# Causal attention, selective scan and ternary feed-forward block with layer norms

A Trainium2 kernel in raw Bass, and a series of changes to it. Each change is traced through the code, then its result is given.

The kernel runs five hand-synchronised instruction streams over fixed SBUF and PSUM buffers, and semaphores order every hand-over between engines. The tensor engine projects `qkv` in eight tiles while the scalar and vector engines prepare the convolution, `delta` and the first of the ternary weights `wq` and the pool engine starts on the scores; a causal softmax over four positions comes after. A selective scan follows, with 16 states for each of two channel halves: the tensor engine spreads the B and C rows, the vector engine scans, the pool engine multiplies by C and the tensor engine sums in `p_y`. The gated result is added to `x1`, normalised into `x2`, rounded to integers with `MAGIC`, and sent through a quantised feed-forward pipeline of eight token tiles. Double-buffered slots `k` and counts such as `s_scan`, `s_cs` and `s_hq` keep the loops apart.

## The inputs

The reference program's inputs, by name, type and shape:

~~~text
x: float32 [4, 256, 256]
ctx_1024: float32 [4, 256, 128]
L0_attn_weight_qkv: float32 [768, 256]
L0_attn_weight_out: float32 [256, 256]
L0_xattn_in_proj_w: float32 [256, 128]
L0_xattn_conv_w: float32 [256, 4]
L0_xattn_conv_b: float32 [256]
L0_xattn_x_proj_w: float32 [40, 256]
L0_xattn_dt_proj_w: float32 [256, 8]
L0_xattn_dt_proj_b: float32 [256]
L0_xattn_A_log: float32 [256, 16]
L0_xattn_D: float32 [256]
L0_ffn_w_gate: float32 [1024, 256]
L0_ffn_w_up: float32 [1024, 256]
L0_ffn_w_down: float32 [256, 1024]
~~~

## The kernel

This version passes the check below.

~~~python
import concourse.bass as bass
from concourse import mybir
from contextlib import ExitStack
ALU = mybir.AluOpType
ACT = mybir.ActivationFunctionType
AX = mybir.AxisListType
F32 = mybir.dt.float32
BF16 = mybir.dt.bfloat16
P = 128
L, N, E = 4, 256, 256
H, DH = 16, 16
B, S, DM = 4, 256, 128
DI, DS, DC, DR = 256, 16, 4, 8
FI = 1024
T = L * N
NT = T // P
HALF = DI // P
BT = B * S
BANK = 512
ATT_SCALE = DH ** -0.5
LN_EPS = 1e-5
Q_EPS = 1e-5
MAGIC = 1.5 * 2.0 ** 23
MASKED = -1e30
NPAR = DC + 3 + DS
BC = 2 * DS
PARTS = 3
def build(nc, xt, x, wqkv, wo, ctxt, inp, par, xproj, dtproj, wgate, wup, wdown, out):
    with ExitStack() as ctx:
        def sb(name, shape, dt=F32):
            return ctx.enter_context(nc.sbuf_tensor(name, shape, dt))
        def psum(name, shape, dt=F32):
            return ctx.enter_context(nc.psum_tensor(name, shape, dt))
        def sem(name):
            return ctx.enter_context(nc.semaphore(name))
        ident = sb("ident", [P, P])
        ident_bf = sb("ident_bf", [P, P], BF16)
        ones = sb("ones", [P, P])
        pick = sb("pick", [PARTS * BC, BC])
        sel = sb("sel", [PARTS * BC, BC, P], BF16)
        magic = sb("magic", [P, 1])
        mhalf = sb("mhalf", [P, NT])
        spare = sb("spare", [P, 2])
        d_diag = sb("d_diag", [P, HALF, P])
        x_sb = sb("x_sb", [P, NT, E])
        xt_sb = sb("xt_sb", [P, 2, T])
        wqkv_sb = sb("wqkv_sb", [P, 2, 3 * E])
        wo_sb = sb("wo_sb", [P, 2, E])
        ctx_sb = sb("ctx_sb", [DM, BT])
        inp_sb = sb("inp_sb", [DM, DI])
        par_sb = sb("par_sb", [P, HALF, NPAR])
        xproj_sb = sb("xproj_sb", [P, HALF, PARTS * BC + DR])
        dtproj_sb = sb("dtproj_sb", [DR, DI])
        wraw = sb("wraw", [P, 3, 2048])
        wq = sb("wq", [P, 3, 2048], BF16)
        qkv = sb("qkv", [P, NT, 3 * E])
        sc = sb("sc", [P, L, L, 2 * H])
        mx = sb("mx", [P, L, 2 * H])
        den = sb("den", [P, L, 2 * H])
        ot_sb = sb("ot_sb", [P, 2, T])
        x1 = sb("x1", [P, NT, E])
        u = sb("u", [P, HALF, BT])
        delta = sb("delta", [P, HALF, BT])
        du = sb("du", [P, HALF, BT])
        a_neg = sb("a_neg", [P, HALF, DS])
        dt_lo = sb("dt_lo", [DR, BT])
        mid = sb("mid", [PARTS * BC, BT], BF16)
        bc3 = sb("bc3", [PARTS * BC, BT], BF16)
        decay = sb("decay", [P, 2, B, S])
        state = sb("state", [P, 2, BT])
        c_rep = sb("c_rep", [P, 2, BT])
        cs = sb("cs", [P, 2, BT])
        y = sb("y", [P, HALF, BT])
        bn = sb("bn", [P, NT, 6])
        mv = sb("mv", [P, NT, 2])
        vv = sb("vv", [P, NT])
        rstd = sb("rstd", [P, NT])
        wsum = sb("wsum", [P, 3])
        wscale = sb("wscale", [P, 3])
        thr = sb("thr", [P, 3])
        nthr = sb("nthr", [P, 3])
        xmax = sb("xmax", [P, NT])
        xs = sb("xs", [P, NT])
        xr = sb("xr", [P, NT])
        gscale = sb("gscale", [P, 2 * NT])
        uscale = sb("uscale", [P, NT])
        uscale127 = sb("uscale127", [P, NT])
        hmax = sb("hmax", [P, 2])
        hs = sb("hs", [P, 2])
        hr = sb("hr", [P, 2])
        hr2 = sb("hr2", [P, 2])
        oscale = sb("oscale", [P, NT])
        prod = [a[:].rearrange("p k (l w) -> p (k l) w", l=2) for a in (state, cs)]
        o_sb = y[:].rearrange("p h (l w) -> p (h l) w", l=2)
        rest = ctx_sb[0:PARTS * BC, :]
        conv = delta
        soft = y
        qflat = qkv[:].rearrange("p t w -> p (t w)")
        sz = qflat[:, 0:2048].rearrange("p (t e) -> p t e", e=E)
        xq = qflat[:, 2048:3072].bitcast(BF16).rearrange("p (t e) -> p t e", e=E)
        xqt = qflat[:, 3072:4096].bitcast(BF16).rearrange("p (e t) -> p e t", e=2)
        hq = qflat[:, 4096:5120].bitcast(BF16).rearrange("p (k o) -> p k o", k=2)
        hqt = qflat[:, 5120:6144].bitcast(BF16).rearrange("p (k j t) -> p k j t", k=2, j=8)
        x2 = x_sb
        xqf = ot_sb[:].rearrange("p h t -> p (h t)").rearrange("p (t e) -> p t e", e=E)
        gate = c_rep
        hid = cs
        qf = state
        fin = decay[:].rearrange("p a b s -> p a (b s)")
        p_y = psum("p_y", [P, 2 * BANK])
        p_b = [psum("p_b0", [P, 2 * BANK]), psum("p_b1", [P, 2 * BANK])]
        p_c = psum("p_c", [P, 2 * BANK])
        s_inp, s_ctx0, s_ctx1, s_par, s_proj, s_xt, s_wqkv, s_x, s_wo = map(sem, ["s_inp", "s_ctx0", "s_ctx1", "s_par", "s_proj", "s_xt", "s_wqkv", "s_x", "s_wo"])
        s_wraw = [sem(f"s_wraw{i}") for i in range(3)]
        s_out = [sem("s_out0"), sem("s_out1")]
        s_const = sem("s_const")
        s_sel = sem("s_sel")
        s_masked = sem("s_masked")
        s_dve = sem("s_dve")
        s_act = sem("s_act")
        s_pool = sem("s_pool")
        s_xin = sem("s_xin")
        s_conv = sem("s_conv")
        s_u = sem("s_u")
        s_qkv = sem("s_qkv")
        s_qkv_sb = sem("s_qkv_sb")
        s_xdbl = sem("s_xdbl")
        s_dtlo = sem("s_dtlo")
        s_high = sem("s_high")
        s_bc = sem("s_bc")
        s_dt0 = sem("s_dt0")
        s_dt1 = sem("s_dt1")
        s_soft = sem("s_soft")
        s_wabs = sem("s_wabs")
        s_x2 = sem("s_x2")
        s_gscale = sem("s_gscale")
        s_wscale = sem("s_wscale")
        s_ffn = sem("s_ffn")
        s_os = sem("s_os")
        s_bn = sem("s_bn")
        s_wtot = sem("s_wtot")
        s_wq = sem("s_wq")
        s_qk = sem("s_qk")
        s_qkr = sem("s_qkr")
        s_sub = sem("s_sub")
        s_exp = sem("s_exp")
        s_prob = sem("s_prob")
        s_pv = sem("s_pv")
        s_abs = sem("s_abs")
        s_pv3 = sem("s_pv3")
        s_tap = sem("s_tap")
        s_relu = sem("s_relu")
        s_rest = sem("s_rest")
        s_du = sem("s_du")
        s_brep, s_crep, s_dbu, s_decay, s_scan, s_csb, s_cs, s_sum = map(
            sem, ["s_brep", "s_crep", "s_dbu", "s_decay", "s_scan", "s_csb", "s_cs", "s_sum"])
        s_zero = sem("s_zero")
        s_y = sem("s_y")
        s_ddiag = sem("s_ddiag")
        s_ot = sem("s_ot")
        s_ot_sb = sem("s_ot_sb")
        s_oproj = sem("s_oproj")
        s_res1 = sem("s_res1")
        s_var = sem("s_var")
        s_rstd = sem("s_rstd")
        s_x1 = sem("s_x1")
        s_sz = sem("s_sz")
        s_yz = sem("s_yz")
        s_yt = sem("s_yt")
        s_xr = sem("s_xr")
        s_xqf = sem("s_xqf")
        s_xq = sem("s_xq")
        s_xqtp = sem("s_xqtp")
        s_xqt = sem("s_xqt")
        s_gu, s_gate, s_hid, s_hr, s_qf, s_hq, s_hqtp, s_hqt, s_down, s_res3, s_var3, s_rstd3, s_fin = map(
            sem, ["s_gu", "s_gate", "s_hid", "s_hr", "s_qf", "s_hq", "s_hqtp", "s_hqt", "s_down", "s_res3",
                  "s_var3", "s_rstd3", "s_fin"])
        block = ctx.enter_context(nc.Block())
        def cols(c):
            return slice(c * BANK, (c + 1) * BANK)
        def pv(engine, dst, l, m):
            return engine.tensor_tensor(
                dst.rearrange("p (h q d) -> p h q d", h=2, d=DH),
                qkv[:, 2 * m:2 * m + 2, 2 * E:].rearrange("p h (q d) -> p h q d", d=DH),
                sc[:, l, m, :].rearrange("p (h q) -> p h q", h=2).unsqueeze(3).to_broadcast([P, 2, H, DH]), ALU.mult)
        @block.sync
        def _(sp):
            sp.dma_start(inp_sb[:], inp).then_inc(s_inp, 16)
            for c in range(2):
                sp.dma_start(ctx_sb[:, cols(c)], ctxt[:, cols(c)]).then_inc((s_ctx0, s_ctx1)[c], 16)
            sp.dma_start(par_sb[:], par).then_inc(s_par, 16)
            sp.dma_start(xt_sb[:], xt).then_inc(s_xt, 16)
            sp.dma_start(wqkv_sb[:], wqkv).then_inc(s_wqkv, 16)
            sp.dma_start(xproj_sb[:], xproj).then_inc(s_proj, 16)
            sp.dma_start(dtproj_sb[:], dtproj).then_inc(s_proj, 16)
            for i, w in enumerate((wgate, wup, wdown)):
                sp.dma_start(wraw[:, i, :], w).then_inc(s_wraw[i], 16)
            sp.dma_start(wo_sb[:], wo).then_inc(s_wo, 16)
            sp.dma_start(x_sb[:], x).then_inc(s_x, 16)
            with sp.Fori(0, NT // 2) as pair:
                for k in range(2):
                    t = pair * 2 + k
                    sp.wait_ge(s_fin, t + 1)
                    sp.dma_start(out[:, bass.ds(t, 1), :], fin[:, k:k + 1, 0:E]).then_inc(s_out[k], 16)
            for k in range(2):
                sp.wait_ge(s_out[k], 16 * NT // 2)
        @block.tensor
        def _(pe):
            pe.wait_ge(s_inp, 16)
            for h in range(HALF):
                for c in range(2):
                    if h == 0:
                        pe.wait_ge((s_ctx0, s_ctx1)[c], 16)
                    mm = pe.matmul((p_y, p_b[0])[h][:, cols(c)], inp_sb[:, h * P:(h + 1) * P], ctx_sb[:, cols(c)],
                                   start=True, stop=True)
                mm.then_inc(s_xin, 1)
            def qkv_tile(t):
                if t >= 2:
                    pe.wait_ge(s_qkv_sb, t - 1)
                for lo, hi in ((0, BANK), (BANK, 3 * E)):
                    for e in range(2):
                        mm = pe.matmul((p_b[1], p_c)[t % 2][:, lo:hi], xt_sb[:, e, t * P:(t + 1) * P],
                                       wqkv_sb[:, e, lo:hi], start=(e == 0), stop=(e == 1))
                mm.then_inc(s_qkv, 1)
            pe.wait_ge(s_xt, 16)
            pe.wait_ge(s_wqkv, 16)
            for t in range(3):
                qkv_tile(t)
            pe.wait_ge(s_proj, 32)
            pe.wait_ge(s_u, 2)
            for c in range(2):
                for h in range(HALF):
                    mm = pe.matmul(p_b[0][0:PARTS * BC + DR, cols(c)], xproj_sb[:, h, :], u[:, h, cols(c)],
                                   start=(h == 0), stop=(h == 1))
            mm.then_inc(s_xdbl, 1)
            qkv_tile(3)
            pe.wait_ge(s_const, 4)
            pe.wait_ge(s_wabs, 3)
            pe.matmul(p_y[:, 0:3], ones[:], wsum[:], start=True, stop=True).then_inc(s_wtot, 1)
            pe.wait_ge(s_dtlo, 1)
            for h in range(HALF):
                if h == 0:
                    pe.wait_ge(s_wscale, 1)
                else:
                    pe.wait_ge(s_rest, 1)
                for c in range(2):
                    mm = pe.matmul((p_y, p_b[0])[h][:, cols(c)], dtproj_sb[:, h * P:(h + 1) * P], dt_lo[:, cols(c)],
                                   start=True, stop=True)
                mm.then_inc((s_dt0, s_dt1)[h], 1)
            for t in range(4, NT):
                qkv_tile(t)
            def rep(dst, row, c):
                return pe.matmul(dst[:, cols(c)], sel[:, bass.ds(row, 1), :], bc3[:, cols(c)], start=True, stop=True)
            def b_row(i, r, k, c, first=False):
                if not first:
                    pe.wait_ge(s_scan, i * 2 - 3 + c)
                rep(p_b[k], r, c).then_inc(s_brep, 1)
            def c_row(i, r, first=False):
                if not first:
                    pe.wait_ge(s_csb, i)
                rep(p_c, DS + r, 0)
                rep(p_c, DS + r, 1).then_inc(s_crep, 1)
            def d_u(h, c):
                pe.matmul(p_y[:, cols(c)], d_diag[:, h, :], u[:, h, cols(c)], start=True, stop=False)
            def sum_state(i, k, c, stop=False):
                pe.wait_ge(s_cs, i * 2 + c + 1)
                pe.matmul(p_y[:, cols(c)], ident[:], cs[:, k, cols(c)], start=False, stop=stop).then_inc(s_sum, 1)
            pe.wait_ge(s_qkv_sb, NT)
            pe.wait_ge(s_relu, 2)
            pe.wait_ge(s_wo, 16)
            for g in range(2):
                pe.wait_ge(s_pv, g + 1)
                if g == 1:
                    pe.wait_ge(s_ot_sb, 1)
                for tt in range(4):
                    for e in range(2):
                        t = g * 4 + tt
                        mm = pe.transpose(p_c[:, e * BANK + tt * P:e * BANK + (tt + 1) * P],
                                          o_sb[:, t // 2, (t % 2) * E + e * P:(t % 2) * E + (e + 1) * P], ident[:])
                mm.then_inc(s_ot, 1)
                pe.wait_ge(s_ot_sb, g + 1)
                for tt in range(4):
                    for e in range(2):
                        mm = pe.matmul((p_y, p_b[1])[g][:, tt * E:(tt + 1) * E],
                                       ot_sb[:, e, (g * 4 + tt) * P:(g * 4 + tt + 1) * P], wo_sb[:, e, :],
                                       start=(e == 0), stop=(e == 1))
                mm.then_inc(s_oproj, 1)
                if g == 0:
                    pe.wait_ge(s_sel, 1)
                    pe.wait_ge(s_bc, 2)
                    for c in range(2):
                        b_row(0, 0, 0, c, first=True)
            c_row(0, 0, first=True)
            pe.wait_ge(s_res1, 2)
            pe.wait_ge(s_ddiag, 1)
            for c in range(2):
                b_row(1, 1, 1, c, first=True)
            c_row(1, 1)
            for c in range(2):
                d_u(0, c)
            for c in range(2):
                b_row(2, 2, 0, c)
            c_row(2, 2)
            def row(i, r, k, stop=False, start=None):
                for c in range(2):
                    b_row(i, r, k, c)
                    if start is not None:
                        pe.wait_ge(s_y, c + 1)
                        d_u(start, c)
                    sum_state(i - 3, 1 - k, c, stop=stop)
                c_row(i, r)
            row(3, 3, 1)
            with pe.Fori(0, (DS - 4) // 2) as pair:
                for k in range(2):
                    row(pair * 2 + 4 + k, pair * 2 + 4 + k, k)
            for r in range(4):
                row(DS + r, r, r % 2, stop=(r == 2), start=(1 if r == 3 else None))
            with pe.Fori(0, (DS - 4) // 2) as pair:
                for k in range(2):
                    row(pair * 2 + DS + 4 + k, pair * 2 + 4 + k, k)
            for i in range(2 * DS - 3, 2 * DS):
                for c in range(2):
                    sum_state(i, i % 2, c, stop=(i == 2 * DS - 1))
            pe.wait_ge(s_scan, 4 * DS)
            for g in range(2):
                pe.wait_ge(s_yz, g + 1)
                for tt in range(4):
                    b, c = g * 2 + tt // 2, tt % 2
                    for h in range(HALF):
                        mm = pe.transpose(p_b[g][:, tt * E + h * P:tt * E + (h + 1) * P],
                                          y[:, h, b * S + c * P:b * S + (c + 1) * P], ident[:])
                mm.then_inc(s_yt, 1)
            pe.wait_ge(s_csb, 2 * DS)
            for g in range(2):
                pe.wait_ge(s_xq, g + 1)
                dst = p_c[:, cols(g)].bitcast(BF16)
                for e in range(2):
                    for tt in range(4):
                        mm = pe.transpose(dst[:, (e * 4 + tt) * P:(e * 4 + tt + 1) * P],
                                          xq[:, g * 4 + tt, e * P:(e + 1) * P], ident_bf[:])
                mm.then_inc(s_xqtp, 1)
            def gate_up(t, first=False):
                for c in range(2):
                    if not first:
                        pe.wait_ge(s_hid, 2 * t + c - 1)
                    for i, dst in ((0, p_y), (1, p_b[0])):
                        w = wq[:, i, :].rearrange("p (e o) -> p e o", e=2)
                        for e in range(2):
                            mm = pe.matmul(dst[:, cols(c)], xqt[:, e, bass.ds(t * P, P)], w[:, e, cols(c)],
                                           start=(e == 0), stop=(e == 1))
                    mm.then_inc(s_gu, 1)
            wd = wq[:, 2, :].rearrange("p (k o) -> p k o", k=8)
            def turn_down(t, k, first=False):
                pe.wait_ge(s_hq, t + 1)
                dst = p_b[1][:, cols(k)].bitcast(BF16)
                for j in range(8):
                    mm = pe.transpose(dst[:, j * P:(j + 1) * P], hq[:, k, j * P:(j + 1) * P], ident_bf[:])
                mm.then_inc(s_hqtp, 1)
                pe.wait_ge(s_hqt, t + 1)
                if not first:
                    pe.wait_ge(s_res3, t - 1)
                for j in range(8):
                    mm = pe.matmul(p_c[:, k * BANK:k * BANK + E], hqt[:, k, j, :], wd[:, j, :],
                                   start=(j == 0), stop=(j == 7))
                mm.then_inc(s_down, 1)
            pe.wait_ge(s_wq, 3)
            pe.wait_ge(s_xqt, 1)
            pe.wait_ge(s_x2, 1)
            gate_up(0, first=True)
            gate_up(1)
            pe.wait_ge(s_xqt, 2)
            for t in range(2):
                gate_up(t + 2)
                turn_down(t, t, first=True)
            with pe.Fori(0, (NT - 4) // 2) as pair:
                for k in range(2):
                    t = pair * 2 + 2 + k
                    gate_up(t + 2)
                    turn_down(t, k)
            for t in range(NT - 2, NT):
                turn_down(t, t % 2)
        @block.scalar
        def _(act):
            n_act = [0]
            def link(ins):
                n_act[0] += 1
                ins.then_inc(s_act, 1)
                act.wait_ge(s_act, n_act[0])
            def qkv_out(t):
                act.wait_ge(s_qkv, t + 1)
                act.activation(qkv[:, t, :], (p_b[1], p_c)[t % 2][:, 0:3 * E], ACT.Copy).then_inc(s_qkv_sb, 1)
            act.wait_ge(s_par, 16)
            for h in range(HALF):
                act.wait_ge(s_xin, h + 1)
                act.activation(conv[:, h, :], (p_y, p_b[0])[h][:], ACT.Identity, scale=par_sb[:, h, DC - 1:DC],
                               bias=par_sb[:, h, DC:DC + 1]).then_inc(s_tap, 1)
            for h in range(HALF):
                act.wait_ge(s_conv, h + 1)
                act.activation(u[:, h, :], conv[:, h, :], ACT.Silu).then_inc(s_u, 1)
                if h == 0:
                    qkv_out(0)
            link(act.activation(a_neg[:], par_sb[:, :, DC + 3:], ACT.Exp))
            qkv_out(1)
            qkv_out(2)
            act.wait_ge(s_xdbl, 1)
            act.activation(dt_lo[:], p_b[0][PARTS * BC:PARTS * BC + DR, :], ACT.Copy).then_inc(s_dtlo, 1)
            act.activation(bc3[:], p_b[0][0:PARTS * BC, :], ACT.Copy).then_inc(s_high, 1)
            qkv_out(3)
            for h in range(HALF):
                act.wait_ge((s_dt0, s_dt1)[h], 1)
                act.activation(soft[:, h, :], (p_y, p_b[0])[h][:], ACT.Abs,
                               bias=par_sb[:, h, DC + 1:DC + 2]).then_inc(s_abs, 1)
                act.wait_ge(s_abs, h + 1)
                act.activation(soft[:, h, :], soft[:, h, :], ACT.Exp, scale=-1.0).then_inc(s_act, 1)
                n_act[0] += 1
                qkv_out(4 + h)
            act.wait_ge(s_act, n_act[0])
            for h in range(HALF):
                act.activation(soft[:, h, :], soft[:, h, :], ACT.Ln, bias=1.0).then_inc(s_soft, 1)
            qkv_out(6)
            link(act.activation(a_neg[:], a_neg[:], ACT.Copy, scale=-1.0))
            qkv_out(7)
            act.wait_ge(s_sub, 1)
            act.activation(sc[:], sc[:], ACT.Exp, scale=ATT_SCALE).then_inc(s_exp, 1)
            for g in range(2):
                act.wait_ge(s_ot, g + 1)
                act.activation(ot_sb[:, :, g * BANK:(g + 1) * BANK], p_c[:].rearrange("p (e t) -> p e t", e=2),
                               ACT.Copy).then_inc(s_ot_sb, 1)
            act.wait_ge(s_zero, 1)
            act.wait_ge(s_du, 2)
            def decays(h, i, n, k, first=False):
                if not first:
                    act.wait_ge(s_scan, i * 2 - 2)
                act.activation(decay[:, k, :, 1:S], delta[:, h, :].rearrange("p (b s) -> p b s", b=B)[:, :, 1:S],
                               ACT.Exp, scale=a_neg[:, h, bass.ds(n, 1)]).then_inc(s_decay, 1)
            def c_out(i, k, first=False):
                if not first:
                    act.wait_ge(s_cs, i * 2 - 2)
                act.wait_ge(s_crep, i + 1)
                act.activation(c_rep[:, k, :], p_c[:], ACT.Copy).then_inc(s_csb, 1)
            for k in range(2):
                decays(0, k, k, k, first=True)
                c_out(k, k, first=True)
            with act.Fori(0, (DS - 2) // 2) as pair:
                for k in range(2):
                    decays(0, pair * 2 + 2 + k, pair * 2 + 2 + k, k)
                    c_out(pair * 2 + 2 + k, k)
            for k in range(2):
                decays(1, DS + k, k, k)
                c_out(DS + k, k)
            for c in range(2):
                act.wait_ge(s_sum, 2 * DS - 1 + c)
                act.activation(y[:, 0, cols(c)], p_y[:, cols(c)], ACT.Copy).then_inc(s_y, 1)
            with act.Fori(0, (DS - 2) // 2) as pair:
                for k in range(2):
                    decays(1, pair * 2 + DS + 2 + k, pair * 2 + 2 + k, k)
                    c_out(pair * 2 + DS + 2 + k, k)
            act.wait_ge(s_x1, 1)
            act.activation(sz, x1[:], ACT.Silu).then_inc(s_sz, 1)
            for g in range(2):
                act.wait_ge(s_xr, g + 1)
                for t in range(4 * g, 4 * g + 4):
                    ins = act.activation(xqf[:, t, :], x2[:, t, :], ACT.Identity, scale=xr[:, t:t + 1], bias=magic[:])
                ins.then_inc(s_xqf, 1)
            for g in range(2):
                act.wait_ge(s_xqtp, g + 1)
                act.activation(xqt[:, :, g * BANK:(g + 1) * BANK],
                               p_c[:, cols(g)].bitcast(BF16).rearrange("p (e t) -> p e t", e=2),
                               ACT.Copy).then_inc(s_xqt, 1)
            def gates(t, k, first=False):
                if not first:
                    act.wait_ge(s_hid, 2 * t - 2)
                for c in range(2):
                    act.wait_ge(s_gu, 2 * t + c + 1)
                    act.activation(gate[:, k, cols(c)], p_y[:, cols(c)], ACT.Silu,
                                   scale=gscale[:, bass.ds(t * 2 + c, 1)]).then_inc(s_gate, 1)
            def scaled(t, k, first=False):
                act.wait_ge(s_hr, t + 1)
                if not first:
                    act.wait_ge(s_hq, t - 1)
                act.activation(qf[:, k, :], hid[:, k, :], ACT.Identity, scale=hr2[:, k:k + 1],
                               bias=magic[:]).then_inc(s_qf, 1)
            def turned(t, k, first=False):
                act.wait_ge(s_hqtp, t + 1)
                if not first:
                    act.wait_ge(s_down, t - 1)
                act.activation(hqt[:, k, :, :].rearrange("p j t -> p (j t)"), p_b[1][:, cols(k)].bitcast(BF16),
                               ACT.Copy).then_inc(s_hqt, 1)
            act.wait_ge(s_gscale, 1)
            gates(0, 0, first=True)
            gates(1, 1, first=True)
            scaled(0, 0, first=True)
            gates(2, 0)
            scaled(1, 1, first=True)
            turned(0, 0, first=True)
            gates(3, 1)
            scaled(2, 0)
            turned(1, 1, first=True)
            with act.Fori(0, (NT - 4) // 2) as pair:
                for k in range(2):
                    t = pair * 2 + 2 + k
                    gates(t + 2, k)
                    scaled(t + 1, 1 - k)
                    turned(t, k)
            scaled(NT - 1, 1)
            turned(NT - 2, 0)
            turned(NT - 1, 1)
        @block.gpsimd
        def _(pool):
            n_pool = [0]
            def link(ins):
                n_pool[0] += 1
                ins.then_inc(s_pool, 1)
                pool.wait_ge(s_pool, n_pool[0])
            pool.memset(ones[:], 1.0).then_inc(s_const, 1)
            pool.memset(magic[:], MAGIC).then_inc(s_const, 1)
            pool.memset(mhalf[:], -0.5).then_inc(s_const, 1)
            link(pool.memset(pick[:], 0.0))
            for q in range(PARTS):
                link(pool.affine_select(out=pick[:], in_=pick[:], compare_op=ALU.not_equal, fill=1.0, base=-q * BC,
                                        pattern=[[-1, BC]], channel_multiplier=1))
            pool.wait_ge(s_const, 3)
            link(pool.affine_select(out=ident[:], in_=ones[:], compare_op=ALU.is_equal, fill=0.0, base=0,
                                    pattern=[[-1, P]], channel_multiplier=1))
            pool.tensor_copy(ident_bf[:], ident[:]).then_inc(s_const, 1)
            pool.memset(decay[:], 0.0).then_inc(s_zero, 1)
            qs = qkv[:].rearrange("p (l h) w -> p l h w", l=L)
            for l in range(L):
                pool.wait_ge(s_qkv_sb, 2 * l + 2)
                if l >= 2:
                    pool.wait_ge(s_qkr, l - 1)
                pool.tensor_tensor(prod[l % 2][:, 0:l + 1, :].rearrange("p m (h e) -> p m h e", h=2),
                                   qs[:, 0:l + 1, :, E:2 * E],
                                   qs[:, l:l + 1, :, 0:E].to_broadcast([P, l + 1, 2, E]), ALU.mult).then_inc(s_qk, 1)
            pool.wait_ge(s_prob, 1)
            for m in range(L - 1):
                dst = o_sb[:, L - 1, :] if m == 0 else prod[1][:, m, :]
                ins = pv(pool, dst, L - 1, m)
            link(ins)
            for m in range(1, L - 1):
                ins = pool.tensor_tensor(o_sb[:, L - 1, :], o_sb[:, L - 1, :], prod[1][:, m, :], ALU.add)
                if m == 1:
                    link(ins)
            ins.then_inc(s_pv3, 1)
            def times_c(i, k, first=False):
                pool.wait_ge(s_csb, i + 1)
                for c in range(2):
                    if not first:
                        pool.wait_ge(s_sum, i * 2 - 3 + c)
                    pool.wait_ge(s_scan, i * 2 + c + 1)
                    pool.tensor_tensor(cs[:, k, cols(c)], state[:, k, cols(c)], c_rep[:, k, cols(c)],
                                       ALU.mult).then_inc(s_cs, 1)
            pool.wait_ge(s_var, 2)
            pool.tensor_tensor(rstd[:], vv[:], mhalf[:], ALU.pow).then_inc(s_rstd, 1)
            pool.wait_ge(s_pv, 2)
            for k in range(2):
                times_c(k, k, first=True)
            with pool.Fori(0, DS - 1) as pair:
                for k in range(2):
                    times_c(pair * 2 + 2 + k, k)
            for g in range(2):
                pool.wait_ge(s_var, g + 3)
                pool.tensor_tensor(rstd[:, 4 * g:4 * g + 4], vv[:, 4 * g:4 * g + 4], mhalf[:, 0:4],
                                   ALU.pow).then_inc(s_rstd, 1)
            def ints(t, k, first=False):
                pool.wait_ge(s_qf, t + 1)
                if not first:
                    pool.wait_ge(s_hqtp, t - 1)
                pool.tensor_tensor(spare[:, k:k + 1], mhalf[:, 0:1], mhalf[:, 0:1], ALU.mult)
                pool.tensor_scalar(hq[:, k, :], qf[:, k, :], -MAGIC, 1.0, ALU.add, ALU.mult).then_inc(s_hq, 1)
            def norm(t, k, first=False):
                pool.wait_ge(s_var3, t + 1)
                if not first:
                    pool.wait_ge(s_fin, t - 1)
                pool.tensor_tensor(rstd[:, k:k + 1], vv[:, k:k + 1], mhalf[:, 0:1], ALU.pow).then_inc(s_rstd3, 1)
            ints(0, 0, first=True)
            ints(1, 1, first=True)
            norm(0, 0, first=True)
            ints(2, 0)
            norm(1, 1, first=True)
            with pool.Fori(0, (NT - 4) // 2) as pair:
                for k in range(2):
                    t = pair * 2 + 2 + k
                    ints(t + 1, 1 - k)
                    norm(t, k)
            ints(NT - 1, 1)
            norm(NT - 2, 0)
            norm(NT - 1, 1)
        @block.vector
        def _(dve):
            n_dve = [0]
            def link(ins):
                n_dve[0] += 1
                ins.then_inc(s_dve, 1)
                dve.wait_ge(s_dve, n_dve[0])
            dve.memset(sc[:], MASKED).then_inc(s_masked, 1)
            dve.wait_ge(s_pool, 4)
            dve.tensor_copy(sel[:], pick[:].unsqueeze(2).to_broadcast([PARTS * BC, BC, P])).then_inc(s_sel, 1)
            for h in range(HALF):
                dve.wait_ge(s_tap, h + 1)
                xin = (p_y, p_b[0])[h][:].rearrange("p (b s) -> p b s", b=B)
                acc = conv[:, h, :].rearrange("p (b s) -> p b s", b=B)
                for j in range(1, DC):
                    ins = dve.scalar_tensor_tensor(acc[:, :, j:], xin[:, :, 0:S - j], par_sb[:, h, DC - 1 - j:DC - j],
                                                   acc[:, :, j:], ALU.mult, ALU.add)
                    if j < DC - 1:
                        link(ins)
                ins.then_inc(s_conv, 1)
            dve.wait_ge(s_const, 4)
            for h in range(HALF):
                ins = dve.tensor_scalar(d_diag[:, h, :], ident[:], par_sb[:, h, DC + 2:DC + 3], None, ALU.mult)
            ins.then_inc(s_ddiag, 1)
            for i in range(3):
                dve.wait_ge(s_wraw[i], 16)
                dve.tensor_reduce(wsum[:, i:i + 1], wraw[:, i, :], AX.X, ALU.add,
                                  apply_absolute_value=True).then_inc(s_wabs, 1)
            dve.wait_ge(s_high, 1)
            dve.tensor_tensor(rest, p_b[0][0:PARTS * BC, :], bc3[:], ALU.subtract).then_inc(s_rest, 1)
            dve.wait_ge(s_wtot, 1)
            dve.tensor_scalar(wscale[:], p_y[:, 0:3], 1.0 / (FI * E), Q_EPS, ALU.mult, ALU.add).then_inc(s_wscale, 1)
            dve.wait_ge(s_rest, 1)
            link(dve.tensor_copy(mid[:], rest))
            dve.tensor_tensor(bc3[2 * BC:, :], rest[2 * BC:, :], mid[2 * BC:, :], ALU.subtract).then_inc(s_bc, 1)
            dve.tensor_copy(bc3[BC:2 * BC, :], mid[BC:2 * BC, :]).then_inc(s_bc, 1)
            dve.wait_ge(s_wscale, 1)
            dve.tensor_scalar(thr[:], wscale[:], 0.5, None, ALU.mult)
            link(dve.tensor_scalar(nthr[:], wscale[:], -0.5, None, ALU.mult))
            for h in range(HALF):
                dve.wait_ge(s_abs, h + 1)
                dve.tensor_scalar(delta[:, h, :], (p_y, p_b[0])[h][:], par_sb[:, h, DC + 1:DC + 2], 0.0,
                                  ALU.add, ALU.max).then_inc(s_relu, 1)
            def below(i):
                return dve.tensor_scalar(wq[:, i, :], wraw[:, i, :], nthr[:, i:i + 1], None, ALU.is_lt)
            def above(i):
                dve.scalar_tensor_tensor(wq[:, i, :], wraw[:, i, :], thr[:, i:i + 1], wq[:, i, :], ALU.is_gt,
                                         ALU.subtract).then_inc(s_wq, 1)
            link(below(0))
            above(0)
            for h in range(HALF):
                dve.wait_ge(s_soft, h + 1)
                link(dve.tensor_tensor(delta[:, h, :], delta[:, h, :], soft[:, h, :], ALU.add))
                dve.tensor_tensor(du[:, h, :], delta[:, h, :], u[:, h, :], ALU.mult).then_inc(s_du, 1)
            dve.wait_ge(s_masked, 1)
            for l in range(L):
                if l == L - 1:
                    link(below(1))
                    above(1)
                dve.wait_ge(s_qk, l + 1)
                dve.tensor_reduce(sc[:, l, 0:l + 1, :], prod[l % 2][:, 0:l + 1, :].rearrange("p m (h d) -> p m h d", d=DH),
                                  AX.X, ALU.add).then_inc(s_qkr, 1)
            dve.wait_ge(s_qkr, 4)
            scv = sc[:].rearrange("p l m g -> p l g m")
            link(dve.tensor_reduce(mx[:], scv, AX.X, ALU.max))
            dve.tensor_tensor(sc[:], sc[:], mx[:].unsqueeze(2).to_broadcast([P, L, L, 2 * H]),
                              ALU.subtract).then_inc(s_sub, 1)
            below(2)
            dve.wait_ge(s_exp, 1)
            link(dve.tensor_reduce(den[:], scv, AX.X, ALU.add))
            link(dve.reciprocal(den[:], den[:]))
            dve.tensor_tensor(sc[:], sc[:], den[:].unsqueeze(2).to_broadcast([P, L, L, 2 * H]),
                              ALU.mult).then_inc(s_prob, 1)
            dve.wait_ge(s_prob, 1)
            pv(dve, o_sb[:, 0, :], 0, 0)
            pv(dve, o_sb[:, 1, :], 1, 0)
            link(pv(dve, prod[0][:, 0, :], 1, 1))
            dve.tensor_tensor(o_sb[:, 1, :], o_sb[:, 1, :], prod[0][:, 0, :], ALU.add).then_inc(s_pv, 1)
            pv(dve, o_sb[:, 2, :], 2, 0)
            pv(dve, prod[0][:, 1, :], 2, 1)
            link(pv(dve, prod[0][:, 2, :], 2, 2))
            link(dve.tensor_tensor(prod[0][:, 1, :], prod[0][:, 1, :], prod[0][:, 2, :], ALU.add))
            dve.tensor_tensor(o_sb[:, 2, :], o_sb[:, 2, :], prod[0][:, 1, :], ALU.add)
            link(pv(dve, prod[0][:, 3, :], 3, 3))
            dve.wait_ge(s_pv3, 1)
            dve.tensor_tensor(o_sb[:, 3, :], o_sb[:, 3, :], prod[0][:, 3, :], ALU.add).then_inc(s_pv, 1)
            above(2)
            def inject(h, i, k, c):
                dve.wait_ge(s_brep, i * 2 + c + 1)
                dve.tensor_tensor(p_b[k][:, cols(c)], du[:, h, cols(c)], p_b[k][:, cols(c)],
                                  ALU.mult).then_inc(s_dbu, 1)
            def scan(i, k, following, first=False):
                dve.wait_ge(s_decay, i + 1)
                dec = decay[:, k, :, :].rearrange("p b s -> p (b s)")
                for c in range(2):
                    if following is not None:
                        inject(following, i + 1, 1 - k, c)
                    dve.wait_ge(s_dbu, i * 2 + c + 1)
                    if not first:
                        dve.wait_ge(s_cs, i * 2 - 3 + c)
                    dve.tensor_tensor_scan(state[:, k, cols(c)], dec[:, cols(c)], p_b[k][:, cols(c)], 0.0,
                                           ALU.mult, ALU.add).then_inc(s_scan, 1)
            def stats(a, lo, n):
                for t in range(lo, lo + n):
                    ins = dve.bn_stats(bn[:, t, :], a[:, t, :])
                link(ins)
                for t in range(lo, lo + n):
                    ins = dve.bn_aggr(mv[:, t, :], bn[:, t, :])
                link(ins)
                dve.tensor_scalar(vv[:, lo:lo + n], mv[:, lo:lo + n, 1], LN_EPS, None, ALU.add).then_inc(s_var, 1)
            def standardise(a, lo, n):
                for t in range(lo, lo + n):
                    ins = dve.tensor_scalar(a[:, t, :], a[:, t, :], mv[:, t, 0:1], rstd[:, t:t + 1],
                                            ALU.subtract, ALU.mult)
                return ins
            dve.wait_ge(s_x, 16)
            for g in range(2):
                dve.wait_ge(s_oproj, g + 1)
                dve.tensor_tensor(x1[:, g * 4:(g + 1) * 4, :], x_sb[:, g * 4:(g + 1) * 4, :],
                                  (p_y, p_b[1])[g][:].rearrange("p (t e) -> p t e", e=E), ALU.add).then_inc(s_res1, 1)
                dve.wait_ge(s_res1, g + 1)
                stats(x1, 4 * g, 4)
            for c in range(2):
                inject(0, 0, 0, c)
            for k in range(2):
                scan(k, k, 0, first=True)
            dve.wait_ge(s_rstd, 1)
            standardise(x1, 0, NT).then_inc(s_x1, 1)
            with dve.Fori(0, (DS - 4) // 2) as pair:
                for k in range(2):
                    scan(pair * 2 + 2 + k, k, 0)
            scan(DS - 2, 0, 0)
            scan(DS - 1, 1, 1)
            with dve.Fori(0, (DS - 2) // 2) as pair:
                for k in range(2):
                    scan(pair * 2 + DS + k, k, 1)
            scan(2 * DS - 2, 0, 1)
            scan(2 * DS - 1, 1, None)
            dve.wait_ge(s_sz, 1)
            dve.wait_ge(s_y, 2)
            yv = y[:].rearrange("p h (b s) -> p h b s", b=B)
            szv = sz.rearrange("p (b h) s -> p h b s", h=2)
            dve.tensor_tensor(yv[:, 0], yv[:, 0], szv[:, 0], ALU.mult)
            for g in range(2):
                dve.wait_ge(s_sum, 4 * DS - 1 + g)
                dve.tensor_tensor(yv[:, 1, 2 * g:2 * g + 2], p_y[:, cols(g)].rearrange("p (b s) -> p b s", b=2),
                                  szv[:, 1, 2 * g:2 * g + 2], ALU.mult).then_inc(s_yz, 1)
            for g in range(2):
                dve.wait_ge(s_yt, g + 1)
                ins = dve.tensor_tensor(x2[:, g * 4:(g + 1) * 4, :], x1[:, g * 4:(g + 1) * 4, :],
                                        p_b[g][:].rearrange("p (t e) -> p t e", e=E), ALU.add)
                ins.then_inc(s_x2, 1)
                dve.wait_ge(s_x2, g + 1)
                stats(x2, 4 * g, 4)
            for g in range(2):
                four = slice(4 * g, 4 * g + 4)
                dve.wait_ge(s_rstd, g + 2)
                link(standardise(x2, 4 * g, 4))
                link(dve.tensor_reduce(xmax[:, four], x2[:, four, :], AX.X, ALU.max, apply_absolute_value=True))
                link(dve.tensor_scalar(xs[:, four], xmax[:, four], 1.0 / 127.0, Q_EPS, ALU.mult, ALU.add))
                dve.reciprocal(xr[:, four], xs[:, four]).then_inc(s_xr, 1)
            dve.tensor_scalar(gscale[:].rearrange("p (t c) -> p t c", c=2), xs[:].unsqueeze(2).to_broadcast([P, NT, 2]),
                              wscale[:, 0:1], None, ALU.mult).then_inc(s_gscale, 1)
            link(dve.tensor_scalar(uscale[:], xs[:], wscale[:, 1:2], None, ALU.mult))
            link(dve.tensor_scalar(uscale127[:], uscale[:], 1.0 / 127.0, None, ALU.mult))
            for g in range(2):
                four = slice(4 * g, 4 * g + 4)
                dve.wait_ge(s_xqf, g + 1)
                dve.tensor_scalar(xq[:, four, :], xqf[:, four, :], MAGIC, None, ALU.subtract).then_inc(s_xq, 1)
            def products(t, k, first=False):
                if not first:
                    dve.wait_ge(s_qf, t - 1)
                for c in range(2):
                    dve.wait_ge(s_gate, 2 * t + c + 1)
                    dve.tensor_tensor(hid[:, k, cols(c)], gate[:, k, cols(c)], p_b[0][:, cols(c)],
                                      ALU.mult).then_inc(s_hid, 1)
                dve.wait_ge(s_hid, 2 * t + 2)
                dve.tensor_reduce(hmax[:, k:k + 1], hid[:, k, :], AX.X, ALU.max,
                                  apply_absolute_value=True).then_inc(s_ffn, 1)
                dve.wait_ge(s_ffn, 3 * t + 1)
                dve.tensor_scalar(hs[:, k:k + 1], hmax[:, k:k + 1], uscale127[:, bass.ds(t, 1)], Q_EPS, ALU.mult,
                                  ALU.add).then_inc(s_ffn, 1)
                dve.wait_ge(s_ffn, 3 * t + 2)
                dve.reciprocal(hr[:, k:k + 1], hs[:, k:k + 1]).then_inc(s_ffn, 1)
                dve.wait_ge(s_ffn, 3 * t + 3)
                dve.tensor_scalar(hr2[:, k:k + 1], hr[:, k:k + 1], uscale[:, bass.ds(t, 1)], None,
                                  ALU.mult).then_inc(s_hr, 1)
                dve.tensor_scalar(oscale[:, bass.ds(t, 1)], hs[:, k:k + 1], wscale[:, 2:3], None,
                                  ALU.mult).then_inc(s_os, 1)
            def normalise(t, k):
                dve.wait_ge(s_rstd3, t + 1)
                dve.tensor_scalar(fin[:, k, 0:E], fin[:, k, 0:E], mv[:, k, 0:1], rstd[:, k:k + 1], ALU.subtract,
                                  ALU.mult).then_inc(s_fin, 1)
            def residual(t, k, before=True, stored=False):
                dve.wait_ge(s_down, t + 1)
                dve.wait_ge(s_os, t + 1)
                if stored:
                    dve.wait_ge(s_out[k], (t - k) * 8)
                dve.scalar_tensor_tensor(fin[:, k, 0:E], p_c[:, k * BANK:k * BANK + E], oscale[:, bass.ds(t, 1)],
                                         x2[:, bass.ds(t, 1), :], ALU.mult, ALU.add).then_inc(s_res3, 1)
                dve.wait_ge(s_res3, t + 1)
                dve.bn_stats(bn[:, k, :], fin[:, k, 0:E]).then_inc(s_bn, 1)
                dve.wait_ge(s_bn, 2 * t + 1)
                if before:
                    normalise(t - 1, 1 - k)
                dve.bn_aggr(mv[:, k, :], bn[:, k, :]).then_inc(s_bn, 1)
                dve.wait_ge(s_bn, 2 * t + 2)
                dve.tensor_scalar(vv[:, k:k + 1], mv[:, k, 1:2], LN_EPS, None, ALU.add).then_inc(s_var3, 1)
            products(0, 0, first=True)
            products(1, 1, first=True)
            products(2, 0)
            residual(0, 0, before=False)
            products(3, 1)
            residual(1, 1)
            with dve.Fori(0, (NT - 4) // 2) as pair:
                for k in range(2):
                    t = pair * 2 + 2 + k
                    products(t + 2, k)
                    residual(t, k, stored=True)
            residual(NT - 2, 0, stored=True)
            residual(NT - 1, 1, stored=True)
            normalise(NT - 1, 1)
def kernel(x, ctx_1024, L0_attn_weight_qkv, L0_attn_weight_out, L0_xattn_in_proj_w, L0_xattn_conv_w,
           L0_xattn_conv_b, L0_xattn_x_proj_w, L0_xattn_dt_proj_w, L0_xattn_dt_proj_b, L0_xattn_A_log,
           L0_xattn_D, L0_ffn_w_gate, L0_ffn_w_up, L0_ffn_w_down):
    import numpy as np
    import concourse.bacc as bacc
    from concourse.bass_utils import run_bass_kernel_spmd
    def rows(w, n):
        return np.ascontiguousarray(np.asarray(w).reshape(n, P, -1).transpose(1, 0, 2))
    x = np.asarray(x)
    flat = x.reshape(T, E)
    par = np.concatenate([np.asarray(L0_xattn_conv_w), np.asarray(L0_xattn_conv_b)[:, None],
                          np.asarray(L0_xattn_dt_proj_b)[:, None], np.asarray(L0_xattn_D)[:, None],
                          np.asarray(L0_xattn_A_log)], axis=1)
    xp = np.asarray(L0_xattn_x_proj_w).T
    arrays = {
        "xt": rows(flat.T, 2),
        "x": rows(flat, NT),
        "wqkv": rows(np.asarray(L0_attn_weight_qkv).T, 2),
        "wo": rows(np.asarray(L0_attn_weight_out).T, 2),
        "ctxt": np.ascontiguousarray(np.asarray(ctx_1024).reshape(BT, DM).T),
        "inp": np.ascontiguousarray(np.asarray(L0_xattn_in_proj_w).T),
        "par": rows(par, HALF),
        "xproj": rows(np.concatenate([xp[:, DR:]] * PARTS + [xp[:, :DR]], axis=1), HALF),
        "dtproj": np.ascontiguousarray(np.asarray(L0_xattn_dt_proj_w).T),
        "wgate": rows(np.asarray(L0_ffn_w_gate).T, 2).reshape(P, -1),
        "wup": rows(np.asarray(L0_ffn_w_up).T, 2).reshape(P, -1),
        "wdown": rows(np.asarray(L0_ffn_w_down).T, 8).reshape(P, -1),
    }
    nc = bacc.Bacc("TRN2", target_bir_lowering=False, num_devices=1)
    args = [nc.dram_tensor(name, a.shape, mybir.dt.from_np(a.dtype), kind="ExternalInput").ap()
            for name, a in arrays.items()]
    out = nc.dram_tensor("out", (P, NT, E), F32, kind="ExternalOutput").ap()
    build(nc, *args, out)
    r = run_bass_kernel_spmd(nc, [arrays], core_ids=[0])
    return r.results[0]["out"].transpose(1, 0, 2).reshape(L, N, E)
~~~

## The check

Each version is built for the chip and then run in the instruction-level simulator with its race detector on. The run must end, and the outputs must be finite and agree with the reference within bounds. A version can fail by a data race (a PSUM bank conflict among them), a semaphore race, a deadlock, NaN or inf, wrong values, a read of memory that it has not written, or a refusal by the build. The simulator fills memory that was never written with NaN and refuses most reads of bytes that still belong to an earlier tile.

## Change 1, to the kernel above

~~~diff
--- before.py
+++ after.py
@@ -418,8 +418,9 @@
             for h in range(HALF):
                 act.activation(soft[:, h, :], soft[:, h, :], ACT.Ln, bias=1.0).then_inc(s_soft, 1)
             qkv_out(6)
-            link(act.activation(a_neg[:], a_neg[:], ACT.Copy, scale=-1.0))
+            act.activation(a_neg[:], a_neg[:], ACT.Copy, scale=-1.0).then_inc(s_act, 1)
             qkv_out(7)
+            act.wait_ge(s_act, 4)
             act.wait_ge(s_sub, 1)
             act.activation(sc[:], sc[:], ACT.Exp, scale=ATT_SCALE).then_inc(s_exp, 1)
             for g in range(2):
~~~

The change drops the immediate wait after the scalar engine negates `a_neg`, keeps the increment of `s_act`, and waits for `s_act` to reach 4 after `qkv_out(7)`. Two things are to be checked: whether `s_act` reaches 4 only once the negating copy has finished, and whether every read of `a_neg` in `decays` comes after that wait.

`s_act` is raised by four scalar instructions. `link(act.activation(a_neg[:], par_sb[:, :, DC + 3:], ACT.Exp))` gives 1 and waits for it. The two `Exp` writes of `soft` give 2 and 3, and `act.wait_ge(s_act, n_act[0])` asks for 3 ahead of both `Ln`. The negating copy gives the fourth. The Trainium skill (PSUM — Partial Sum Buffer) states that an increment attached to an engine instruction fires on its completion, so 4 means that the copy has finished.

Between the copy and the wait stands `qkv_out(7)`, which reads `p_c` and writes `qkv[:, 7, :]`. It needs `s_qkv` at 8; the tensor engine's tile 7 asks for `s_qkv_sb` at 6, which `qkv_out(5)` has given.

`a_neg` is read as `scale=a_neg[:, h, bass.ds(n, 1)]` in `decays`. Those calls stand after `act.wait_ge(s_zero, 1)`, further down the same scalar program than `act.wait_ge(s_act, 4)`, so every decay uses negated values.

Verdict: it passes the check.

Result: the version passed the check.

## Change 2, to the kernel above

~~~diff
--- before.py
+++ after.py
@@ -389,18 +389,18 @@
             def qkv_out(t):
                 act.wait_ge(s_qkv, t + 1)
                 act.activation(qkv[:, t, :], (p_b[1], p_c)[t % 2][:, 0:3 * E], ACT.Copy).then_inc(s_qkv_sb, 1)
+            act.wait_ge(s_const, 3)
+            act.activation(spare[:, 0:1], mhalf[:, 0:1], ACT.Silu)
             act.wait_ge(s_par, 16)
             for h in range(HALF):
                 act.wait_ge(s_xin, h + 1)
                 act.activation(conv[:, h, :], (p_y, p_b[0])[h][:], ACT.Identity, scale=par_sb[:, h, DC - 1:DC],
                                bias=par_sb[:, h, DC:DC + 1]).then_inc(s_tap, 1)
             for h in range(HALF):
+                qkv_out(h)
                 act.wait_ge(s_conv, h + 1)
                 act.activation(u[:, h, :], conv[:, h, :], ACT.Silu).then_inc(s_u, 1)
-                if h == 0:
-                    qkv_out(0)
             link(act.activation(a_neg[:], par_sb[:, :, DC + 3:], ACT.Exp))
-            qkv_out(1)
             qkv_out(2)
             act.wait_ge(s_xdbl, 1)
             act.activation(dt_lo[:], p_b[0][PARTS * BC:PARTS * BC + DR, :], ACT.Copy).then_inc(s_dtlo, 1)
~~~

The change starts the scalar engine with a `Silu` from `mhalf` into `spare`, and calls `qkv_out(0)` and `qkv_out(1)` each ahead of the matching `Silu` into `u`. Two things are to be checked: whether the write of `spare` is ordered after the memset of `mhalf` and before the writes in `ints`, and whether `s_qkv` can reach 2 without `s_u`.

`s_const` gets 1, 2 and 3 from the pool's memsets of `ones`, `magic` and `mhalf`. Its fourth increment, on `pool.tensor_copy(ident_bf[:], ident[:])`, stands behind `pool.wait_ge(s_const, 3)`. A value of 3 is therefore made of the three memsets, and `mhalf` is written when the new `Silu` reads it. The other writer of `spare` is the `tensor_tensor` in `ints`, behind `pool.wait_ge(s_qf, t + 1)`. `s_qf` comes from `scaled`, far later in the scalar queue, which the Trainium skill (PSUM — Partial Sum Buffer) calls strict FIFO, so the two writes are ordered.

`qkv_tile(0)` and `qkv_tile(1)` skip the wait under `if t >= 2:` and, like the `inp_sb` products ahead of them, wait only for input loads. They write `p_b[1]` and `p_c`, while `p_y` and `p_b[0]` hold the convolution input. `pe.wait_ge(s_u, 2)` stands after `qkv_tile(2)`, so `s_qkv` reaches 2 with `s_u` at 0. `qkv_tile(2)` needs `s_qkv_sb` at 1, from `qkv_out(0)`. `s_conv` follows `s_tap` on the vector engine, so both writes of `u` come and release the tensor engine.

Verdict: it passes the check.

Result: the version passed the check.

## Change 3, on top of change 1

~~~diff
--- before.py
+++ after.py
@@ -407,14 +407,10 @@
             act.activation(bc3[:], p_b[0][0:PARTS * BC, :], ACT.Copy).then_inc(s_high, 1)
             qkv_out(3)
             for h in range(HALF):
-                act.wait_ge((s_dt0, s_dt1)[h], 1)
-                act.activation(soft[:, h, :], (p_y, p_b[0])[h][:], ACT.Abs,
-                               bias=par_sb[:, h, DC + 1:DC + 2]).then_inc(s_abs, 1)
                 act.wait_ge(s_abs, h + 1)
                 act.activation(soft[:, h, :], soft[:, h, :], ACT.Exp, scale=-1.0).then_inc(s_act, 1)
-                n_act[0] += 1
                 qkv_out(4 + h)
-            act.wait_ge(s_act, n_act[0])
+            act.wait_ge(s_act, 3)
             for h in range(HALF):
                 act.activation(soft[:, h, :], soft[:, h, :], ACT.Ln, bias=1.0).then_inc(s_soft, 1)
             qkv_out(6)
@@ -627,7 +623,9 @@
             dve.tensor_scalar(thr[:], wscale[:], 0.5, None, ALU.mult)
             link(dve.tensor_scalar(nthr[:], wscale[:], -0.5, None, ALU.mult))
             for h in range(HALF):
-                dve.wait_ge(s_abs, h + 1)
+                dve.wait_ge((s_dt0, s_dt1)[h], 1)
+                dve.tensor_scalar(soft[:, h, :], (p_y, p_b[0])[h][:], par_sb[:, h, DC + 1:DC + 2], 0.0,
+                                  ALU.add, ALU.max).then_inc(s_abs, 1)
                 dve.tensor_scalar(delta[:, h, :], (p_y, p_b[0])[h][:], par_sb[:, h, DC + 1:DC + 2], 0.0,
                                   ALU.add, ALU.max).then_inc(s_relu, 1)
             def below(i):
~~~

The change replaces the scalar engine's `Abs` into `soft` with a vector `tensor_scalar` that adds the bias and takes the maximum with zero, and waits for `s_act` at a literal 3. Two things are to be checked: whether `s_act` reaches 3 only after both `Exp` writes of `soft`, and whether `soft` holds the argument that `Exp` and `Ln` need for `delta` to be the softplus.

`s_act` takes 1 from the `Exp` of `a_neg`, for which `link` waits. The two passes raise it to 2 and 3, with one `Exp` of `soft[:, h, :]` each, and the negating copy that gives 4 stands below `act.wait_ge(s_act, 3)`. The literal 3 therefore covers both `Exp` writes, and `Ln` reads finished data. `s_abs` now comes from the vector engine behind `s_dt0` or `s_dt1`, so each `Exp` reads a half of `soft` that is written.

Let z be the `dtproj_sb` product plus the bias `par_sb[:, h, DC + 1:DC + 2]`. `delta` starts as max(z, 0) and has `soft` added. Softplus is max(z, 0) + ln(1 + exp(−|z|)), so the `Exp` with `scale=-1.0` needs |z|. The new line, with `ALU.add, ALU.max` and 0.0, stores max(z, 0).

For z ≥ 0 the two agree. For every z < 0, `soft` is 0, `Exp` gives 1 and `Ln` with `bias=1.0` gives ln 2 = 0.693. At z = −1 softplus is 0.313, at z = −3 it is 0.049. `delta` feeds both `du` and `decay`, so the scan's inputs and decays are wrong.

Verdict: it gives wrong values.

Result: the version gave wrong values.

~~~text
output 0 (4, 256, 256): relative error 2.418e-01 (under 2e-2 is asked for); farthest at (0, 72, 118): -7.41282844543457 for 9.124675750732422
~~~
